# A change to a kernel

A Trainium2 kernel in raw Bass. Each change is traced through the code before it is run; then its result is given, and at the end why.

## The inputs

From the reference program:

~~~python
kernel_name = 'mk_xattn_ffn_d1_seqx_r2_26bdc1'
~~~

The reference program's inputs, by name, type and shape:

~~~text
x: float32 [8, 224, 512]
ctx_1024: float32 [8, 750, 512]
L0_xattn_wq: float32 [512, 512]
L0_xattn_bq: float32 [512]
L0_xattn_wk: float32 [512, 512]
L0_xattn_bk: float32 [512]
L0_xattn_wv: float32 [512, 512]
L0_xattn_bv: float32 [512]
L0_xattn_wo: float32 [512, 512]
L0_xattn_bo: float32 [512]
L0_ffn_w_gate: float32 [1408, 512]
L0_ffn_w_up: float32 [1408, 512]
L0_ffn_w_down: float32 [512, 1408]
~~~

## The kernel

This version passes the check below. Parts that the changes do not touch are left out, as marked.

~~~python
from contextlib import ExitStack
import concourse.bass as bass
from concourse import mybir
F32 = mybir.dt.float32
F32R = mybir.dt.float32r
ALU = mybir.AluOpType
ACT = mybir.ActivationFunctionType
AX = mybir.AxisListType
P = 128
B, SQ, D = 8, 224, 512
SK = 750
H = 16
DK = D // H
KC = D // P
HG = P // DK
G = H // HG
UNITS = B * G
STACK = 3 * DK + 2
QT = SQ // 2
KH = 376
K_HALVES = ((0, KH), (KH, SK - KH))
CH = 125
# ... lines 23 to 29 left out
SLICES = ((0, 512), (512, 512), (1024, 384))
W_ITEMS = 3 * FC
W_BATCH = (W_ITEMS - 1) // B
# ... lines 33 to 36 left out
EARLY_GROUPS, EARLY_ITEMS = 4, 16
# ... lines 38 to 43 left out
def wait(eng, sem, value):
    if not isinstance(value, int) or value > 0:
        eng.wait_ge(sem, value)
# ... lines 47 to 52 left out
def scale_att(nc, pool, t, att_lo, att_r, att_in, r_in, att_scaled):
    pool.wait_ge(att_in, t * 16 + 16)
# ... lines 55 to 66 left out
class Quantiser:
# ... lines 68 to 81 left out
    def scales(self, dve, n, slot, src, width, again=False):
        nb = width // BLK
        s = self.scale[:, slot, 0:nb]
        wait(dve, self.value_ready, n if again else n - 1)
        self.nc.vector.tensor_reduce(self.bmax[:, slot, 0:nb], by_block(src), axis=AX.X, op=ALU.max,
                                     apply_absolute_value=True).then_inc(self.bmax_ready, 1)
        wait(dve, self.bmax_ready, n + 1)
        self.nc.vector.tensor_scalar(s, self.bmax[:, slot, 0:nb], 1.0 / 6.0, TINY, ALU.mult, ALU.max
                                     ).then_inc(self.scale_ready, 1)
        wait(dve, self.scale_ready, n + 1)
        self.nc.vector.reciprocal(self.inv[:, slot, 0:nb], s).then_inc(self.inv_ready, 1)
        wait(dve, self.inv_ready, n + 1)
        self.nc.vector.tensor_scalar(self.ninv[:, slot, 0:nb], self.inv[:, slot, 0:nb], -DOWN, None,
                                     ALU.mult).then_inc(self.ninv_ready, 1)
    def ratios(self, pool, n, slot, src, width):
        wait(pool, self.ninv_ready, n + 1)
        wait(pool, self.value_ready, n)
# ... lines 99 to 101 left out
    def magnitudes(self, act, n, mag, width):
        wait(act, self.ratio_ready, n + 1)
        self.nc.scalar.activation(mag[:, 0:width], self.code[:, 0:width], ACT.Abs, scale=STEP
                                  ).then_inc(self.mag_ready, 1)
    def codes(self, dve, n, mag, width):
        code, mag = self.code[:, 0:width], mag[:, 0:width]
        wait(dve, self.mag_ready, n + 1)
        self.nc.vector.scalar_tensor_tensor(out=code, in0=mag, scalar=FLOOR, in1=code, op0=ALU.max,
                                            op1=ALU.add).then_inc(self.sum_ready, 1)
        wait(dve, self.sum_ready, n + 1)
        self.nc.vector.scalar_tensor_tensor(out=code, in0=mag, scalar=FLOOR, in1=code, op0=ALU.max,
                                            op1=ALU.subtract).then_inc(self.code_ready, 1)
    def values(self, pool, n, slot, dst, width, parts=None):
        wait(pool, self.code_ready, n + 1)
# ... lines 116 to 120 left out
def make_identity(pool, identity, ready, before=0):
    pool.memset(identity[:, :], 0.0).then_inc(ready, 1)
# ... lines 123 to 146 stand in the diff
        w_bank = ctx.enter_context(nc.psum_tensor("w_bank", [P, 512], F32))
        identity_ready, stack_ready = sem("identity_ready0"), sem("stack_ready")
        eps_ready = sem("eps_ready0")
        wq_loaded = [sem(f"wq_loaded{c}") for c in range(KC)]
        w_loaded = [None, sem("w_loaded1"), sem("w_loaded2")]
        wq_hi_ready, wq_lo_ready = sem("wq_hi_ready"), sem("wq_lo_ready")
        w_hi_ready, bq_loaded = sem("w_hi_ready"), sem("bq_loaded")
        x_loaded = [sem(f"x_loaded{i}") for i in range(X_SLOTS)]
        stats_ready, std_ready, rstd_ready, xn_ready = (
# ... lines 156 to 164 stand in the diff
        def _(sp):
            xv = x.rearrange("(b t p) d -> b p t d", t=2, p=QT)
            def load_x(b):
                wait(sp, xn_ready, 2 * (b - X_SLOTS + 1))
# ... lines 169 to 180 stand in the diff
            for b in range(B):
                if b + X_SLOTS < B:
                    load_x(b + X_SLOTS)
                if b == B - 1:
                    sp.wait_ge(item_copied, 1)
                    sp.dma_start(w_s[0], w_T[:, :, :]).then_inc(item_stored, 16)
                for groups in [(0, G)] if b < B - 1 else [(g, g + 1) for g in range(G)]:
                    sp.wait_ge(q_lo_ready, G * b + groups[1])
                    for hl, t in enumerate((qst_hi, qst_lo)):
# ... lines 190 to 212 stand in the diff
                act.wait_ge(stats_ready, 4 * b + 4)
                nc.scalar.activation(std[:, :], mv[:, :, 1], ACT.Sqrt, bias=eps[:, :]
                                     ).then_inc(std_ready, 1)
            def x_hi(b):
                for t in range(2):
                    act.wait_ge(xT_done, 2 * b + t + 1)
                    nc.scalar.activation(xT_hi[:, b % 2, :, t * QT:(t + 1) * QT],
                                         t_banks[t][:, 0:KC * QT].rearrange("p (c q) -> p c q", c=KC),
                                         ACT.Copy).then_inc(xT_hi_ready, 1)
            def weights_hi(b):
# ... lines 223 to 235 stand in the diff
            for b in range(B):
                if b + 2 < B:
                    norm(b + 2)
                if b + 1 < B:
                    x_hi(b + 1)
                if b == B - 1:
                    act.wait_ge(item_T, 1)
                    nc.scalar.activation(w_T[:, :, :], w_bank[:, :].rearrange("p (c q) -> p c q", c=KC), ACT.Copy
                                         ).then_inc(item_copied, 1)
                for g in range(G):
                    act.wait_ge(q_done, G * b + g + 1)
                    if g == 0:
                        wait(act, q_stored[b % 2], 32 * (b // 2))
                    nc.scalar.activation(qst_hi[:, b % 2, g, :], q_banks[g][:, 0:SQ], ACT.Identity,
                                         bias=bq_sb[:, g:g + 1]).then_inc(q_hi_ready, 1)
                if b < 4:
# ... lines 252 to 257 stand in the diff
                s = b % X_SLOTS
                dve.wait_ge(x_loaded[s], 16 * (b // X_SLOTS + 1))
                wait(dve, xn_ready, 2 * b)
# ... lines 261 to 268 left out
                wait(dve, xT_done, 2 * (b - 1))
                for t in range(2):
                    nc.vector.tensor_scalar(xn[:, b % 2, t, :], xt[:, s, t, :], mv[:, t, 0:1],
                                            rstd[:, t:t + 1], ALU.subtract, ALU.mult
                                            ).then_inc(xn_ready, 1)
            def x_lo(b):
                for t in range(2):
                    dve.wait_ge(xT_hi_ready, 2 * b + t + 1)
                    s = slice(t * QT, (t + 1) * QT)
                    nc.vector.tensor_tensor(
# ... lines 279 to 294 stand in the diff
            dve.wait_ge(bq_loaded, 16)
            for b in range(B):
                if b + 2 < B:
                    norm(b + 2)
                if b + 1 < B:
                    x_lo(b + 1)
                for g in range(G):
                    dve.wait_ge(q_hi_ready, G * b + g + 1)
                    nc.vector.scalar_tensor_tensor(
# ... lines 304 to 316 stand in the diff
                for t in range(2):
                    pe.wait_ge(xn_ready, 2 * b + t + 1)
                    wait(pe, xT_lo_ready, 2 * b + t - 1)
# ... lines 320 to 326 left out
            for b in range(B):
                if 1 < b + 1 < B:
                    turn_x(b + 1)
                if b == B - 1:
# ... lines 331 to 334 left out
                    last.then_inc(item_T, 1)
# ... lines 336 to 338 left out
                for g in range(G):
                    wait(pe, q_lo_ready, G * (b - 1) + g + 1)
# ... lines 341 to 350 left out
def unit_plan(g, last):
# ... lines 352 to 375 left out
    for op in main[:end]:
        plan.append(op)
        if op[0] in ("max", "scores"):
# ... lines 379 to 393 stand in the diff
        probs = sb("probs", [CH, HG, NCH * SQ])
        half_sum = sb("half_sum", [CH, HG, 3 * SQ])
        ones = sb("ones", [CH, DK])
# ... lines 397 to 402 left out
        wt = sb("wt1", [P, W_BATCH, 512])
        w_T = sb("w_T1", [P, 2, KC, P])
        quant = Quantiser(nc, sb, sem, "w", 512, 2)
        max_banks = ctx.enter_context(nc.psum_tensor("max_banks", [P, 2, 2, 512], F32))
        score_banks = [ctx.enter_context(nc.psum_tensor(f"score_bank{i}", [P, 512], F32))
                       for i in range(2)]
        max_turned = max_banks[0:4 * HG, 1, 1, KH:KH + QT]
# ... lines 410 to 417 stand in the diff
        first_k_stacked = [sem(f"first_k_stacked{j}") for j in range(HG)]
# ... lines 419 to 434 left out
        K_DMAS, Q_DMAS, M_DMAS = 3 * HG, 3, 2
# ... lines 436 to 441 stand in the diff
        def products_bank(g, last):
# ... lines 443 to 462 left out
        def _(sp):
            ctx_v = ctxT.rearrange("b (c p) s -> b p c s", p=P)
            sp.dma_start(bk_sb[:, :], bk).then_inc(bk_loaded, 16)
            def load_q(b, g):
                for r, hl in enumerate((0, 1, 0)):
                    src = q_s[hl, bass.ds(b, 1), g * P:(g + 1) * P, :].rearrange(
                        "b (j i) q -> i (b j) q", i=DK)
                    sp.dma_start(qstack[r * DK:(r + 1) * DK, g, :, :].bitcast(F32), src
                                 ).then_inc(q_stacked[g], 16)
# ... lines 472 to 478 stand in the diff
                for r in range(2):
                    dst = qstack[96 + r:97 + r, g, :, :].rearrange("o h (t q) -> o (h t) q", t=2)
                    sp.dma_start(dst.bitcast(F32), mrow[2 * HG * r:2 * HG * (r + 1), :].bitcast(F32)
                                 ).then_inc(m_stacked[g], 16)
            def load_items(b):
                sp.dma_start(wt[:, :, :], w_items[bass.ds(b * W_BATCH + 1, W_BATCH)].rearrange(
                    "n p c -> p n c")).then_inc(items_loaded, 16)
            def load_early(g):
                if g == 0:
                    sp.wait_ge(ctx_lo_ready, ctx_lo_count(B - 1, KC - 1))
                    sp.dma_start(wo_raw, woT.rearrange("(c p) n -> p c n", p=P)
                                 ).then_inc(wo_loaded, 16)
                    for k in range(2):
                        sp.wait_ge(att_stored[k], 64)
                    sp.dma_start(bv_sb[:, :], bv).then_inc(bv_loaded, 16)
                    sp.dma_start(att_lo[:, :, :].bitcast(F32), att_s[:, 0:P].rearrange(
                        "(c p) q -> p c q", p=P)).then_inc(att_in, 16)
                    sp.wait_ge(k_split, 2 * UNITS)
                    sp.wait_ge(v_ready, NCH * B)
                else:
                    if g == 1:
                        for k in range(2):
                            sp.wait_ge(att_stored[k], 64 * (B - 1))
# ... lines 502 to 510 left out
                    for k in (2 * g - 2, 2 * g - 1) if g < G - 1 else ():
                        first, end = W_GROUPS[k]
                        sp.dma_start(early_w[:, first:end].bitcast(F32),
                                     w_s[first:end].rearrange("n p c q -> p n c q")
                                     ).then_inc(ffw_loaded[k], 16)
            def store_att(bb, g, ready):
                sp.wait_ge(att_ready, ready)
                sp.dma_start(att_s[g * P:(g + 1) * P, bass.ds(bb, SQ)], att[:, g % 2, 0:SQ]
                             ).then_inc(att_stored[g % 2], 16)
# ... lines 520 to 525 stand in the diff
                if V == AHEAD - 1:
                    sp.wait_ge(mrow_ready, 1)
# ... lines 528 to 530 left out
            def batch(b, last):
                snap = (lambda v: v) if isinstance(b, int) else sp.snap
                next_b = snap(b + 1)
                items_used = snap(b * W_BATCH + W_BATCH)
                v = [{"scores": snap(b * (PAIRS * G) + PAIRS * g), "att": snap(b * G + g),
                      "k": snap(b * (2 * G) + (2 * (g + AHEAD) + 2)), "m": snap(b * G + (g + 2)),
                      "wT": [snap(b * W_BATCH + k + 1) for k in (2 * g - 2, 2 * g - 1)]}
# ... lines 538 to 544 stand in the diff
                    with_k = ("K", 0) in plans[g, last][1]
                    bb, gg = (b, g + AHEAD) if g == 0 else (next_b, g - 1)
                    if with_k:
                        wait(sp, scores_done, v[g]["scores"])
# ... lines 549 to 553 left out
                    for n, k in enumerate(k for kind, k in plans[g, last][1] if kind == "T"):
                        sp.wait_ge(wT_ready, v[g]["wT"][n])
                        sp.dma_start(w_s[bass.ds(b * W_BATCH + (k + 1), 1)].rearrange("n p c q -> p (n c) q"),
                                     w_T[:, k % 2]).then_inc(wT_stored[k % 2], 16)
# ... lines 558 to 568 left out
            batches(sp.Fori, batch)
            store_att((B - 1) * SQ, G - 1, UNITS)
# ... lines 571 to 576 stand in the diff
            pool.wait_ge(const_ready, 1)
            pool.memset(zeros[:, :], 0.0).then_inc(const_ready, 1)
# ... lines 579 to 585 stand in the diff
                                            ).then_inc(ctx_lo_ready, 1)
            def half_sums(b, h):
# ... lines 588 to 590 left out
            def full_sums(b, g, h):
# ... lines 592 to 599 left out
                                        ).then_inc(pool_added, 1)
                pool.wait_ge(pool_added, n + 2)
# ... lines 602 to 608 stand in the diff
                for h in range(HG):
                    half_sums(b, h)
                    quant.values(pool, b * W_BATCH + h, h % 2, wt[:, h, :], 512)
                    if h + 1 < W_BATCH:
                        quant.ratios(pool, b * W_BATCH + (h + 1), (h + 1) % 2, wt[:, h + 1, :], 512)
                if not last:
                    split_ctx(b + 1)
# ... lines 616 to 623 left out
        def _(act):
            def split_ctx(b):
                wait(act, ctx_loaded, b * 16)
                for c in range(KC):
                    nc.scalar.activation(ctx_hi[:, c, :], ctx_raw[:, c, :], ACT.Copy
                                         ).then_inc(ctx_hi_ready, 1)
            def k_hi(g, bank, hh):
                k0, keys = K_HALVES[hh]
                nc.scalar.activation(kT_hi[:, g % 2, k0:k0 + keys], side_banks[bank][:, 0:keys],
                                     ACT.Identity, bias=bk_sb[:, g:g + 1]).then_inc(k_hi_ready, 1)
            def take_products(before, g, b_stored, bank):
                act.wait_ge(pv_done, before + 1)
                wait(act, att_stored[g % 2], b_stored * 64 + 32 * (g // 2))
                nc.scalar.activation(att[:, g % 2, :], side_banks[bank][:, 0:2 * SQ], ACT.Copy
                                     ).then_inc(att_ready, 1)
# ... lines 639 to 645 stand in the diff
                    for j in range(HG):
                        act.wait_ge(first_k_stacked[j], 16 * K_DMAS // HG)
# ... lines 648 to 651 left out
            def batch(b, last):
                for g in range(G):
# ... lines 654 to 658 left out
                    for op, *at in plan:
                        if op == "scores":
                            h, cp = at
                            if cp == 0:
                                bb, gg = (b, g - 1) if g > 0 else (b - 1, G - 1)
                                if h < POOL_HEADS[gg]:
                                    wait(act, sums_ready, sums_count(bb, gg, h))
                                else:
                                    wait(act, dve_sums_ready, dve_sums_count(bb, gg, h))
                            act.wait_ge(scores_done, b * (G * PAIRS) + (PAIRS * g + HALF * h + cp + 1))
# ... lines 669 to 673 left out
                        elif op == "fill":
# ... lines 675 to 678 left out
                            if kind == "T":
                                wait(act, wT_stored[k % 2], b * 32 + 16 * (k // 2))
                                nc.scalar.activation(
                                    w_T[:, k % 2],
                                    side_banks[side(g, n, last)][:, :].rearrange("p (c q) -> p c q", c=KC),
                                    ACT.Copy).then_inc(wT_ready, 1)
# ... lines 685 to 696 left out
                    if g == 0 and not last:
                        act.wait_ge(piece_done, piece_number(b, 1, 0, last))
                        split_ctx(b + 1)
            batches(act.Fori, batch)
# ... lines 701 to 712 stand in the diff
                dve.wait_ge(tile_done, V * (2 * HG) + (2 * h + t + 1))
                nc.vector.reduce_max(mx[:, 2 * h + t:2 * h + t + 1], max_banks[0:QT, t, :, 0:KH],
                                     AX.XY).then_inc(max_ready, 1)
            def early_maxima(V, tiles):
                for n in tiles:
                    maximum(V, *divmod(n, 2))
# ... lines 719 to 734 left out
            def negate(V):
                dve.wait_ge(max_ready, V * (2 * HG) + 2 * HG)
                wait(dve, mT_done, V)
                nc.vector.tensor_tensor(neg[:, 0:2 * HG].bitcast(F32R), zeros[:, :], mx[:, :],
                                        ALU.subtract).then_inc(neg_hi_ready, 1)
                dve.wait_ge(neg_hi_ready, V + 1)
                nc.vector.scalar_tensor_tensor(out=neg[:, 2 * HG:4 * HG], in0=mx[:, :], scalar=-1.0,
                                               in1=neg[:, 0:2 * HG], op0=ALU.mult,
                                               op1=ALU.subtract).then_inc(neg_ready, 1)
            def k_lo(g, bank, hh, count):
                dve.wait_ge(k_hi_ready, count)
                k0, keys = K_HALVES[hh]
                nc.vector.scalar_tensor_tensor(out=kT_lo[:, g % 2, k0:k0 + keys],
                                               in0=side_banks[bank][:, 0:keys],
# ... lines 749 to 755 stand in the diff
                for hh in range(2):
                    k_lo(V, hh, hh, 2 * V + hh + 1)
# ... lines 758 to 799 left out
        def _(pe):
            def max_scores(V, g, h, t):
                wait(pe, max_ready, V * (2 * HG) + (2 * h + t - 1))
# ... lines 803 to 809 stand in the diff
                    pe.wait_ge(k_stacked[g], k_count)
# ... lines 811 to 813 left out
                if n < EARLY:
                    max_scores(V, g, *divmod(n, 2))
            def scores(b, g, h, cp):
                wait(pe, probs_ready, b * (G * PAIRS) + (PAIRS * g + HALF * h + cp - 1))
# ... lines 818 to 834 stand in the diff
                return split_products(nc, side_banks[bank][:, 0:keys], [
                    (wk_hi[:, c, g * P:(g + 1) * P], wk_lo[:, c, g * P:(g + 1) * P],
                     ctx_hi[:, c, k0:k0 + keys], ctx_lo[:, c, k0:k0 + keys])],
                    start=c == 0, stop=c == KC - 1)
            def project_v(n, bank, c):
                s = slice(n * CH, (n + 1) * CH)
                return split_products(nc, side_banks[bank][0:CH, :], [
                    (ctx_hi[:, c, s], ctx_lo[:, c, s], wv_hi[:, c, :], wv_lo[:, c, :])],
                    start=c == 0, stop=c == KC - 1)
            def turn_maxima(V):
                pe.wait_ge(neg_ready, V + 1)
                wait(pe, mrow_ready, V)
# ... lines 847 to 849 left out
            def first_keys(V, hh, c):
                if c == 0:
                    wait(pe, k_split, 2 * V + hh - 1)
# ... lines 853 to 870 left out
            def batch(b, last):
                for g in range(G):
# ... lines 873 to 881 left out
                    for op, *at in plan:
                        if op == "max":
                            max_scores(b * G + (g + 1), (g + 1) % G, *at)
                        elif op == "scores":
# ... lines 886 to 891 stand in the diff
                            bank = side(g, n, last)
                            if quarter == 0:
                                wait(pe, *left[bank])
# ... lines 895 to 914 left out
                    wait(pe, *left[bank])
# ... lines 916 to 948 left out
def feed_forward(nc, x, bo, att_s, w_s, x2_s, out, early_w, raw_buf, wo_raw, wo_loaded, w_loaded,
                 att_lo, bv_sb, att_in, bv_loaded, sums_s, recip_s, att_r, r_in, att_scaled):
    with ExitStack() as ctx:
        def sb(name, shape, dt=F32):
            return ctx.enter_context(nc.sbuf_tensor(name, shape, dt))
        def sem(name):
            return ctx.enter_context(nc.semaphore(name))
# ... lines 956 to 979 left out
        w_hi_ready, w_lo_ready = sem("ffw_hi_ready"), sem("ffw_lo_ready")
# ... lines 981 to 1026 left out
        def _(sp):
            def load_weights(k):
                first, end = W_GROUPS[k]
                sp.dma_start(lo_items(first, end).bitcast(F32),
                             w_s[first:end].rearrange("n p c q -> p n c q")
                             ).then_inc(w_loaded[k], 16)
            def load_att(rows):
                sp.dma_start(att_lo[:, :, :].bitcast(F32), att_s[:, bass.ds(rows, P)].rearrange(
                    "(c p) q -> p c q", p=P)).then_inc(att_in, 16)
                load_recips(sp, recip_s, att_r, rows, r_in)
            sp.dma_start(bo_sb[:, :], bo[None, :].to_broadcast((P, D))).then_inc(bo_loaded, 16)
# ... lines 1038 to 1042 left out
            def step(i, par):
# ... lines 1044 to 1058 left out
                if has_d(i):
                    sp.wait_ge(x2_stored, x2_rows_stored)
                    wait(sp, out_stored, out_bytes)
# ... lines 1062 to 1100 left out
        def _(act):
            act.wait_ge(wo_loaded, 16)
# ... lines 1103 to 1107 left out
            act.wait_ge(bv_loaded, 16)
            def attention_hi(t):
                act.wait_ge(att_scaled, t + 1)
                for c in range(KC):
                    nc.scalar.activation(att_hi[:, c, :], att_r[:, c, :], ACT.Identity,
                                         bias=bv_sb[:, c:c + 1]).then_inc(att_hi_ready, 1)
            def hi_of(group, bank, dst):
                act.wait_ge(T_done, group + 1)
                n = dst.shape[1]
                nc.scalar.activation(dst, t_banks[bank][:, 0:n * P].rearrange("p (c q) -> p c q", c=n),
                                     ACT.Copy).then_inc(T_hi_ready, 1)
# ... lines 1119 to 1127 left out
            def weights_hi(groups):
                for k in groups:
                    act.wait_ge(w_loaded[k], 16)
                    first, end = W_GROUPS[k]
                    nc.scalar.activation(w_hi[:, first:end], lo_items(first, end).bitcast(F32),
                                         ACT.Copy).then_inc(w_hi_ready, 1)
# ... lines 1134 to 1171 left out
        def _(dve):
            def output_weights_lo(chunks):
                for c in chunks:
                    dve.wait_ge(wo_hi_ready, c + 1)
                    nc.vector.tensor_tensor(wo_lo[:, c, :], wo_raw[:, c, :], wo_hi[:, c, :].bitcast(F32),
                                            ALU.subtract).then_inc(wo_lo_ready, 1)
            output_weights_lo((0, 1))
            dve.wait_ge(bv_loaded, 16)
            def attention_lo(t):
                for c in range(KC):
                    dve.wait_ge(att_hi_ready, t * KC + (c + 1))
                    nc.vector.scalar_tensor_tensor(
                        out=att_lo[:, c, :], in0=att_r[:, c, :],
                        scalar=bv_sb[:, c:c + 1], in1=att_hi[:, c, :].bitcast(F32),
                        op0=ALU.add, op1=ALU.subtract).then_inc(att_lo_ready, 1)
            def residual(i):
                dve.wait_ge(o_done, i + 3)
                dve.wait_ge(xb_ready, i + 3)
                wait(dve, x2_stored, i * 16 + 32)
# ... lines 1191 to 1209 left out
            def lo_of(group, bank, hi, lo):
                dve.wait_ge(T_hi_ready, group + 1)
                n = lo.shape[1]
                nc.vector.tensor_tensor(lo, t_banks[bank][:, 0:n * P].rearrange("p (c q) -> p c q", c=n),
                                        hi.bitcast(F32), ALU.subtract).then_inc(T_lo_ready, 1)
# ... lines 1215 to 1223 left out
            def weights_lo(groups):
                for k in groups:
                    dve.wait_ge(w_hi_ready, k + 1)
                    first, end = W_GROUPS[k]
                    lo = lo_items(first, end)
                    nc.vector.tensor_tensor(lo, lo.bitcast(F32), w_hi[:, first:end].bitcast(F32),
                                            ALU.subtract).then_inc(w_lo_ready, 1)
# ... lines 1231 to 1281 left out
        def _(pe):
# ... lines 1283 to 1287 left out
            def turn(group, bank, item, src, width):
                pe.wait_ge(quant.value_ready, item + 1)
                wait(pe, T_lo_ready, group - 1)
# ... lines 1291 to 1298 left out
            def gate_up(i, n):
                c0, width = SLICES[n]
                wait(pe, h_ready, i * 3 + (n + 2))
# ... lines 1302 to 1310 left out
            def step(i, par):
                if has_o(i):
                    wait(pe, x2_ready, i + 2)
# ... lines 1314 to 1334 left out
                if has_d(i):
                    wait(pe, out_ready, i)
# ... lines 1337 to 1346 left out
def bass_cross_attention_ffn(nc, x, ctxT, wqT, bq, wkT, bk, wvT, bv, woT, bo, w_items, out):
    with ExitStack() as ctx:
        q_s = nc.dram_tensor("q_s", [2, B, D, SQ], F32, kind="Internal").ap()
        att_s = nc.dram_tensor("att_s", [D, B * SQ], F32, kind="Internal").ap()
        sums_s = nc.dram_tensor("sums_s", [H, B * SQ], F32, kind="Internal").ap()
        recip_s = nc.dram_tensor("recip_s", [H, B * SQ], F32, kind="Internal").ap()
        w_s = nc.dram_tensor("w_s", [W_ITEMS, P, KC, P], F32, kind="Internal").ap()
        x2_s = nc.dram_tensor("x2_s", [B * SQ, D], F32, kind="Internal").ap()
        early_w = ctx.enter_context(nc.sbuf_tensor("early_w", [P, EARLY_ITEMS, KC, P], F32R))
        raw_buf = ctx.enter_context(nc.sbuf_tensor("raw_buf", [P, KC * SK], F32))
        wk_hi, wk_lo, wv_hi, wv_lo = [
            early_w[:, n * KC:(n + 1) * KC].rearrange("p k c q -> p k (c q)") for n in range(4)]
        ctx_raw = raw_buf[:, :].rearrange("p (c s) -> p c s", c=KC)
        wo_raw = raw_buf[:, 0:KC * D].rearrange("p (c n) -> p c n", c=KC)
        att_lo = ctx.enter_context(nc.sbuf_tensor("att_lo", [P, KC, P], F32R))
        att_r = ctx.enter_context(nc.sbuf_tensor("att_r", [P, KC, P], F32))
        bv_sb = ctx.enter_context(nc.sbuf_tensor("bv_sb", [P, KC], F32))
        wo_loaded, att_in, bv_loaded, r_in, att_scaled = [
            ctx.enter_context(nc.semaphore(name))
# ... lines 1366 to 1376 stand in the diff
                     att_lo, bv_sb, att_in, bv_loaded, sums_s, recip_s, att_r, r_in, att_scaled)
def kernel(**inputs):
# ... lines 1379 to 1386 left out
    w_items = np.concatenate([w[c0 // P:(c0 + width) // P] for c0, width in SLICES for w in w_gu]
# ... lines 1388 to 1405 left out
~~~

## The check

Each version is built for the chip and then run in the instruction-level simulator with its race detector on. The run must end, and the outputs must be finite and agree with the reference within bounds. A version can fail by a data race, a semaphore race, a deadlock, NaN or inf, wrong values, a read of memory that it has not written, or a refusal by the build. The simulator fills memory that was never written with NaN and refuses most reads of bytes that still belong to an earlier tile.

## Change 1, to the kernel above

~~~diff
--- before.py
+++ after.py
@@ -123,24 +123,25 @@
     pool.wait_ge(ready, before + 1)
     pool.affine_select(out=identity[:, :], in_=identity[:, :], compare_op=ALU.not_equal, fill=1.0,
                        base=0, pattern=[[-1, P]], channel_multiplier=1).then_inc(ready, 1)
-def prepare(nc, x, wqT, bq, wkT, wvT, w_items, wk_hi, wk_lo, wv_hi, wv_lo, q_s, w_s, kstack, qstack,
-            ctxT, ctx_raw):
+def prepare(nc, x, wqT, bq, wkT, wvT, w_items, wk_hi, wk_lo, wv_hi, wv_lo, q_s, w_s, early_kstack,
+            ctxT, ctx_raw, ctx_hi, ctx_lo, ctx_hi_ready, ctx_lo_ready, q_stored, item_stored):
     with ExitStack() as ctx:
         def sb(name, shape, dt=F32):
             return ctx.enter_context(nc.sbuf_tensor(name, shape, dt))
         def sem(name):
             return ctx.enter_context(nc.semaphore(name))
         X_SLOTS = 3
-        wraw = sb("wraw", [P, 3, KC, D])
+        qst_hi, qst_lo = sb("qst_hi", [P, 2, G, SQ], F32R), sb("qst_lo", [P, 2, G, SQ], F32R)
+        w_T = sb("w_T0", [P, KC, P])
+        wraw_kv, wraw_q = sb("wraw_kv", [P, 2, KC, D]), sb("wraw_q", [P, KC, D])
         wq_hi, wq_lo = sb("wq_hi", [P, KC, D], F32R), sb("wq_lo", [P, KC, D], F32R)
         bq_sb = sb("bq_sb", [P, G])
         xt, xn = sb("xt", [QT, X_SLOTS, 2, D]), sb("xn", [QT, 2, 2, D])
         st, mv = sb("st", [QT, 2, 6]), sb("mv", [QT, 2, 2])
         std, rstd = sb("std", [QT, 2]), sb("rstd", [QT, 2])
         xT_hi, xT_lo = sb("xT_hi", [P, 2, KC, SQ], F32R), sb("xT_lo", [P, 2, KC, SQ], F32R)
-        qst_hi, qst_lo = sb("qst_hi", [P, 2, G, SQ], F32R), sb("qst_lo", [P, 2, G, SQ], F32R)
         identity, eps = sb("identity0", [P, P]), sb("eps0", [QT, 1])
-        wt, w_T = sb("wt0", [P, 512]), sb("w_T0", [P, KC, P])
+        wt = sb("wt0", [P, 512])
         quant = Quantiser(nc, sb, sem, "w0", 512, 1)
         t_banks = [ctx.enter_context(nc.psum_tensor(f"t_bank0{i}", [P, 512], F32)) for i in range(2)]
         q_banks = [ctx.enter_context(nc.psum_tensor(f"q_bank{i}", [P, 512], F32)) for i in range(4)]
@@ -156,9 +157,7 @@
             sem("stats_ready"), sem("std_ready"), sem("rstd_ready"), sem("xn_ready"))
         xT_done, xT_hi_ready, xT_lo_ready = sem("xT_done"), sem("xT_hi_ready"), sem("xT_lo_ready")
         q_done, q_hi_ready, q_lo_ready = sem("q_done"), sem("q_hi_ready"), sem("q_lo_ready")
-        q_stored = [sem("q_stored0"), sem("q_stored1")]
-        item_loaded, item_T, item_copied, item_stored = (sem("item_loaded0"), sem("item_T0"),
-                                                         sem("item_copied0"), sem("item_stored0"))
+        item_loaded, item_T, item_copied = sem("item_loaded0"), sem("item_T0"), sem("item_copied0")
         first_ctx_loaded = sem("first_ctx_loaded")
         block = ctx.enter_context(nc.Block())
         @block.sync
@@ -169,12 +168,12 @@
                 sp.dma_start(xt[:, b % X_SLOTS], xv[b]).then_inc(x_loaded[b % X_SLOTS], 16)
             load_x(0)
             for c in range(KC):
-                sp.dma_start(wraw[:, 0, c], wqT[c * P:(c + 1) * P, :]).then_inc(wq_loaded[c], 16)
+                sp.dma_start(wraw_q[:, c], wqT[c * P:(c + 1) * P, :]).then_inc(wq_loaded[c], 16)
             sp.dma_start(bq_sb[:, :], bq).then_inc(bq_loaded, 16)
             load_x(1)
             load_x(2)
             for k, w in ((1, wkT), (2, wvT)):
-                sp.dma_start(wraw[:, k], w.rearrange("(c p) n -> p c n", p=P)).then_inc(w_loaded[k], 16)
+                sp.dma_start(wraw_kv[:, k - 1], w.rearrange("(c p) n -> p c n", p=P)).then_inc(w_loaded[k], 16)
             sp.dma_start(wt[:, :], w_items[0]).then_inc(item_loaded, 16)
             sp.dma_start(ctx_raw[:, :, :], ctxT[0].rearrange("(c p) s -> p c s", p=P)
                          ).then_inc(first_ctx_loaded, 16)
@@ -190,23 +189,32 @@
                         sp.dma_start(q_s[hl, b, groups[0] * P:groups[1] * P].rearrange(
                             "(g p) q -> p g q", p=P), t[:, b % 2, groups[0]:groups[1]].bitcast(F32)
                                      ).then_inc(q_stored[b % 2], 16)
-            sp.wait_ge(item_stored, 16)
-            sp.wait_ge(first_ctx_loaded, 16)
-            sp.wait_ge(q_stored[0], 32 * (B // 2))
-            sp.wait_ge(q_stored[1], 32 * (B // 2 - 1) + 32 * G)
         @block.gpsimd
         def _(pool):
             pool.memset(eps[:, :], EPS).then_inc(eps_ready, 1)
             pool.wait_ge(eps_ready, 1)
             make_identity(pool, identity, identity_ready)
             pool.wait_ge(identity_ready, 2)
-            for g in range(G):
+            for g in range(G // 2):
                 for h in range(HG):
                     wait(pool, stack_ready, g * HG + h)
-                    pool.memset(kstack[96:STACK, g, h, :].bitcast(F32), 1.0).then_inc(stack_ready, 1)
-            pool.wait_ge(stack_ready, G * HG)
+                    pool.memset(early_kstack[96:STACK, g, h, :].bitcast(F32), 1.0).then_inc(stack_ready, 1)
+            pool.wait_ge(stack_ready, G // 2 * HG)
+            def weights_lo(n):
+                k, c = divmod(n, KC)
+                pool.wait_ge(w_hi_ready, n + 1)
+                nc.gpsimd.tensor_tensor((wk_lo, wv_lo)[k][:, c, :], wraw_kv[:, k, c],
+                                        (wk_hi, wv_hi)[k][:, c, :].bitcast(F32), ALU.subtract)
+            for n in range(KC + 2):
+                weights_lo(n)
             quant.ratios(pool, 0, 0, wt[:, :], 512)
+            for n in range(KC + 2, 2 * KC):
+                weights_lo(n)
             quant.values(pool, 0, 0, wt[:, :], 512)
+            for c in (0, 2):
+                pool.wait_ge(ctx_hi_ready, c + 1)
+                nc.gpsimd.tensor_tensor(ctx_lo[:, c, :], ctx_raw[:, c, :], ctx_hi[:, c, :].bitcast(F32),
+                                        ALU.subtract).then_inc(ctx_lo_ready, 1)
         @block.scalar
         def _(act):
             def norm(b):
@@ -223,13 +231,13 @@
                 for n in (2 * b, 2 * b + 1):
                     k, c = divmod(n, KC)
                     act.wait_ge(w_loaded[k + 1], 16)
-                    nc.scalar.activation((wk_hi, wv_hi)[k][:, c, :], wraw[:, k + 1, c], ACT.Copy
+                    nc.scalar.activation((wk_hi, wv_hi)[k][:, c, :], wraw_kv[:, k, c], ACT.Copy
                                          ).then_inc(w_hi_ready, 1)
             act.wait_ge(eps_ready, 1)
             norm(0)
             for c in range(KC):
                 act.wait_ge(wq_loaded[c], 16)
-                nc.scalar.activation(wq_hi[:, c], wraw[:, 0, c], ACT.Copy).then_inc(wq_hi_ready, 1)
+                nc.scalar.activation(wq_hi[:, c], wraw_q[:, c], ACT.Copy).then_inc(wq_hi_ready, 1)
             x_hi(0)
             norm(1)
             act.wait_ge(bq_loaded, 16)
@@ -252,6 +260,11 @@
                     weights_hi(b)
                 if b == 3:
                     quant.magnitudes(act, 0, wt[:, :], 512)
+                if b == B - 2:
+                    act.wait_ge(first_ctx_loaded, 16)
+                    for c in range(KC):
+                        nc.scalar.activation(ctx_hi[:, c, :], ctx_raw[:, c, :], ACT.Copy
+                                             ).then_inc(ctx_hi_ready, 1)
         @block.vector
         def _(dve):
             def norm(b):
@@ -279,16 +292,10 @@
                         xT_lo[:, b % 2, :, s],
                         t_banks[t][:, 0:KC * QT].rearrange("p (c q) -> p c q", c=KC),
                         xT_hi[:, b % 2, :, s].bitcast(F32), ALU.subtract).then_inc(xT_lo_ready, 1)
-            def weights_lo(b):
-                for n in (2 * b, 2 * b + 1):
-                    k, c = divmod(n, KC)
-                    dve.wait_ge(w_hi_ready, n + 1)
-                    nc.vector.tensor_tensor((wk_lo, wv_lo)[k][:, c, :], wraw[:, k + 1, c],
-                                            (wk_hi, wv_hi)[k][:, c, :].bitcast(F32), ALU.subtract)
             norm(0)
             for c in range(KC):
                 dve.wait_ge(wq_hi_ready, c + 1)
-                nc.vector.tensor_tensor(wq_lo[:, c], wraw[:, 0, c], wq_hi[:, c].bitcast(F32),
+                nc.vector.tensor_tensor(wq_lo[:, c], wraw_q[:, c], wq_hi[:, c].bitcast(F32),
                                         ALU.subtract).then_inc(wq_lo_ready, 1)
             x_lo(0)
             norm(1)
@@ -304,13 +311,15 @@
                         out=qst_lo[:, b % 2, g, :], in0=q_banks[g][:, 0:SQ], scalar=bq_sb[:, g:g + 1],
                         in1=qst_hi[:, b % 2, g, :].bitcast(F32), op0=ALU.add, op1=ALU.subtract
                     ).then_inc(q_lo_ready, 1)
-                if b < 4:
-                    weights_lo(b)
                 if b == 2:
                     dve.wait_ge(item_loaded, 16)
                     quant.scales(dve, 0, 0, wt[:, :], 512)
                 if b == 4:
                     quant.codes(dve, 0, wt[:, :], 512)
+            for c in (1, 3):
+                dve.wait_ge(ctx_hi_ready, c + 1)
+                nc.vector.tensor_tensor(ctx_lo[:, c, :], ctx_raw[:, c, :], ctx_hi[:, c, :].bitcast(F32),
+                                        ALU.subtract)
         @block.tensor
         def _(pe):
             def turn_x(b):
@@ -379,15 +388,16 @@
             plan += fills[slot * len(fills) // slots:(slot + 1) * len(fills) // slots]
             slot += 1
     return plan + main[end:], pieces
-def attend(nc, ctxT, bk, q_s, w_items, w_s, att_s, wk_hi, wk_lo, wv_hi, wv_lo, kstack, qstack,
-           ctx_raw, woT, early_w, wo_raw, wo_loaded, ffw_loaded, bv, att_lo, bv_sb, att_in, bv_loaded,
+def attend(nc, ctxT, bk, q_s, w_items, w_s, att_s, wk_hi, wk_lo, wv_hi, wv_lo, early_kstack, qstack,
+           ctx_hi, ctx_lo, ctx_hi_ready, ctx_lo_ready, q_stored, item_stored, ctx_raw, woT, early_w,
+           wo_raw, wo_loaded, ffw_loaded, bv, att_lo, bv_sb, att_in, bv_loaded,
            sums_s, recip_s, att_r, r_in, att_scaled):
     with ExitStack() as ctx:
         def sb(name, shape, dt=F32):
             return ctx.enter_context(nc.sbuf_tensor(name, shape, dt))
         def sem(name):
             return ctx.enter_context(nc.semaphore(name))
-        ctx_hi, ctx_lo = sb("ctx_hi", [P, KC, SK], F32R), sb("ctx_lo", [P, KC, SK], F32R)
+        late_kstack = sb("late_kstack", [STACK, G // 2, HG, SK], F32R)
         kT_hi, kT_lo = sb("kT_hi", [P, 2, SK], F32R), sb("kT_lo", [P, 2, SK], F32R)
         bk_sb = sb("bk_sb", [P, G])
         v_sb = sb("v_sb", [CH, NCH, D])
@@ -410,8 +420,7 @@
         side_banks = [ctx.enter_context(nc.psum_tensor(f"side_bank{i}", [P, 512], F32))
                       for i in range(2)]
         const_ready, bk_loaded = sem("const_ready"), sem("bk_loaded")
-        ctx_loaded, ctx_hi_ready = sem("ctx_loaded"), sem("ctx_hi_ready")
-        ctx_lo_ready, first_odd_ready = sem("ctx_lo_ready"), sem("first_odd_ready")
+        ctx_loaded, ones_ready = sem("ctx_loaded"), sem("ones_ready")
         piece_done, k_hi_ready, k_split, v_ready = (sem("piece_done"), sem("k_hi_ready"),
                                                     sem("k_split"), sem("v_ready"))
         k_stacked = [sem(f"k_stacked{i}") for i in range(G)]
@@ -436,6 +445,8 @@
         AHEAD = 3
         FIRST_PIECES = 2 * AHEAD
         plans = {(g, last): unit_plan(g, last) for g in range(G) for last in (False, True)}
+        def kstack(g):
+            return (early_kstack, late_kstack)[g // 2][:, g % 2]
         def side(g, n, last):
             before = sum(len(plans[i, last][1]) + 1 for i in range(g))
             return (before + n) % 2
@@ -472,7 +483,7 @@
             def stack_k(g, by_head=None):
                 for j in range(HG):
                     for r, part in enumerate((kT_hi, kT_hi, kT_lo)):
-                        sp.dma_start(kstack[r * DK:(r + 1) * DK, g, j, :].bitcast(F32),
+                        sp.dma_start(kstack(g)[r * DK:(r + 1) * DK, j, :].bitcast(F32),
                                      part[j * DK:(j + 1) * DK, g % 2, :].bitcast(F32)
                                      ).then_inc(by_head[j] if by_head else k_stacked[g], 16)
             def stack_m(g):
@@ -520,6 +531,8 @@
                 sp.dma_start(sums_s[g * HG:(g + 1) * HG, bass.ds(bb, SQ)], att[0:P:DK, g % 2, SQ:2 * SQ]
                              ).then_inc(att_stored[g % 2], 16)
             load_items(0)
+            sp.wait_ge(q_stored[0], 32 * (B // 2))
+            sp.wait_ge(q_stored[1], 32 * (B // 2 - 1) + 32 * G)
             for V in range(AHEAD):
                 load_q(0, V)
             for V in range(AHEAD):
@@ -538,7 +551,6 @@
                      for g in range(G)]
                 if not last:
                     sp.wait_ge(ctx_lo_ready, snap(ctx_lo_count(b, KC - 1)))
-                    sp.wait_ge(first_odd_ready, KC // 2)
                     sp.dma_start(ctx_raw[:, :, :], ctx_v[bass.ds(next_b, 1)].rearrange(
                         "b p c s -> p (b c) s")).then_inc(ctx_loaded, 16)
                 for g in range(G):
@@ -571,6 +583,7 @@
             for k in range(2):
                 sp.wait_ge(att_stored[k], 32 * UNITS // 2)
                 sp.wait_ge(wT_stored[k], 16 * B * W_BATCH // 2)
+            sp.wait_ge(item_stored, 16)
         @block.gpsimd
         def _(pool):
             pool.memset(ones[:, :], 1.0).then_inc(const_ready, 1)
@@ -579,7 +592,7 @@
             pool.wait_ge(const_ready, 2)
             make_identity(pool, identity, const_ready, 2)
             def split_ctx(b):
-                for c in (0, 2) if isinstance(b, int) and b == 0 else range(KC):
+                for c in range(KC):
                     pool.wait_ge(ctx_hi_ready, b * KC + (c + 1))
                     nc.gpsimd.tensor_tensor(ctx_lo[:, c, :], ctx_raw[:, c, :],
                                             ctx_hi[:, c, :].bitcast(F32), ALU.subtract
@@ -602,7 +615,14 @@
                 nc.gpsimd.tensor_tensor(half_sum[:, h, 0:SQ], half_sum[:, h, 0:SQ],
                                         half_sum[:, h, SQ:2 * SQ], ALU.add).then_inc(sums_ready, 1)
             pool.wait_ge(const_ready, 4)
-            split_ctx(0)
+            pool.wait_ge(q_stored[0], 32 * (B // 2))
+            pool.wait_ge(q_stored[1], 32 * (B // 2 - 1) + 32 * G)
+            pool.wait_ge(item_stored, 16)
+            for g in range(G // 2):
+                for h in range(HG):
+                    wait(pool, ones_ready, g * HG + h)
+                    pool.memset(late_kstack[96:STACK, g, h, :].bitcast(F32), 1.0).then_inc(ones_ready, 1)
+            pool.wait_ge(ones_ready, G // 2 * HG)
             def batch(b, last):
                 quant.ratios(pool, b * W_BATCH, 0, wt[:, 0, :], 512)
                 wait(pool, pv_done, b * G)
@@ -639,7 +659,6 @@
             def row_of_maxima(V):
                 act.wait_ge(mT_done, V + 1)
                 nc.scalar.activation(mrow[:, :], max_turned, ACT.Copy).then_inc(mrow_ready, 1)
-            split_ctx(0)
             act.wait_ge(bk_loaded, 16)
             for V in range(AHEAD):
                 if V >= 2:
@@ -701,12 +720,6 @@
             take_products(UNITS - 1, G - 1, B - 1, products_bank(G - 1, True))
         @block.vector
         def _(dve):
-            def split_first_ctx():
-                for c in (1, 3):
-                    dve.wait_ge(ctx_hi_ready, c + 1)
-                    nc.vector.tensor_tensor(ctx_lo[:, c, :], ctx_raw[:, c, :],
-                                            ctx_hi[:, c, :].bitcast(F32), ALU.subtract
-                                            ).then_inc(first_odd_ready, 1)
             def maximum(V, h, t):
                 if h == 0 and t == 0:
                     wait(dve, neg_ready, V)
@@ -749,7 +762,6 @@
                                                scalar=bk_sb[:, g:g + 1],
                                                in1=kT_hi[:, g % 2, k0:k0 + keys].bitcast(F32),
                                                op0=ALU.add, op1=ALU.subtract).then_inc(k_split, 1)
-            split_first_ctx()
             dve.wait_ge(bk_loaded, 16)
             dve.wait_ge(const_ready, 2)
             for V in range(AHEAD - 1):
@@ -803,7 +815,7 @@
                 for s, k0 in enumerate((0, SK - KH)):
                     last = nc.tensor.matmul(max_banks[0:QT, t, s, 0:KH],
                                             qstack[0:96, g, h, t * QT:(t + 1) * QT],
-                                            kstack[0:96, g, h, k0:k0 + KH], start=True, stop=True)
+                                            kstack(g)[0:96, h, k0:k0 + KH], start=True, stop=True)
                 last.then_inc(tile_done, 1)
             def early_max_scores(V, g, k_count, q_count, n):
                 if n == 0:
@@ -818,17 +830,12 @@
                 for k in range(2):
                     c = 2 * cp + k
                     last = nc.tensor.matmul(score_banks[(HALF * h + cp) % 2][0:CH, k * SQ:(k + 1) * SQ],
-                                            kstack[0:STACK, g, h, c * CH:(c + 1) * CH],
+                                            kstack(g)[0:STACK, h, c * CH:(c + 1) * CH],
                                             qstack[0:STACK, g, h, :],
                                             start=True, stop=True)
                 last.then_inc(scores_done, 1)
             def context_ready(b, c):
-                if isinstance(b, int) and b == 0:
-                    if c % 2:
-                        pe.wait_ge(first_odd_ready, c // 2 + 1)
-                    else:
-                        pe.wait_ge(ctx_lo_ready, c // 2 + 1)
-                else:
+                if not isinstance(b, int) or b > 0:
                     pe.wait_ge(ctx_lo_ready, ctx_lo_count(b, c))
             def project_k(g, bank, hh, c):
                 k0, keys = K_HALVES[hh]
@@ -886,6 +893,8 @@
                             h, cp = at
                             if h == 0 and cp == 0:
                                 pe.wait_ge(m_stacked[g], b * (16 * M_DMAS) + 16 * M_DMAS)
+                            if isinstance(b, int) and b == 0 and g == 2 and h == 0 and cp == 0:
+                                pe.wait_ge(ones_ready, G // 2 * HG)
                             scores(b, g, h, cp)
                         elif op == "fill":
                             n, kind, k, quarter = at
@@ -1366,11 +1375,18 @@
             for name in ("wo_loaded", "att_in", "bv_loaded", "r_in", "att_scaled")]
         ffw_loaded = [ctx.enter_context(nc.semaphore(f"ffw_loaded{i}")) for i in range(len(W_GROUPS))]
         with ExitStack() as kept:
-            kstack = kept.enter_context(nc.sbuf_tensor("kstack", [STACK, G, HG, SK], F32R))
+            early_kstack = kept.enter_context(nc.sbuf_tensor("early_kstack", [STACK, G // 2, HG, SK], F32R))
+            ctx_hi = kept.enter_context(nc.sbuf_tensor("ctx_hi", [P, KC, SK], F32R))
+            ctx_lo = kept.enter_context(nc.sbuf_tensor("ctx_lo", [P, KC, SK], F32R))
+            ctx_hi_ready, ctx_lo_ready, q_stored0, q_stored1, item_stored = [
+                kept.enter_context(nc.semaphore(name))
+                for name in ("ctx_hi_ready", "ctx_lo_ready", "q_stored0", "q_stored1", "item_stored0")]
             qstack = kept.enter_context(nc.sbuf_tensor("qstack", [STACK, G, HG, SQ], F32R))
-            prepare(nc, x, wqT, bq, wkT, wvT, w_items, wk_hi, wk_lo, wv_hi, wv_lo, q_s, w_s, kstack,
-                    qstack, ctxT, ctx_raw)
-            attend(nc, ctxT, bk, q_s, w_items, w_s, att_s, wk_hi, wk_lo, wv_hi, wv_lo, kstack, qstack,
+            prepare(nc, x, wqT, bq, wkT, wvT, w_items, wk_hi, wk_lo, wv_hi, wv_lo, q_s, w_s, early_kstack,
+                    ctxT, ctx_raw, ctx_hi, ctx_lo, ctx_hi_ready, ctx_lo_ready, (q_stored0, q_stored1),
+                    item_stored)
+            attend(nc, ctxT, bk, q_s, w_items, w_s, att_s, wk_hi, wk_lo, wv_hi, wv_lo, early_kstack, qstack,
+                   ctx_hi, ctx_lo, ctx_hi_ready, ctx_lo_ready, (q_stored0, q_stored1), item_stored,
                    ctx_raw, woT, early_w, wo_raw, wo_loaded, ffw_loaded, bv, att_lo, bv_sb, att_in,
                    bv_loaded, sums_s, recip_s, att_r, r_in, att_scaled)
         feed_forward(nc, x, bo, att_s, w_s, x2_s, out, early_w, raw_buf, wo_raw, wo_loaded, ffw_loaded,
~~~

### Trace

**Step 1. The hunks, in order.**
- `prepare` signature: `kstack`, `qstack` out. In come `early_kstack`, `ctx_hi`, `ctx_lo`, two ctx semaphores, `q_stored`, `item_stored`.
- Allocation: `qst_hi`, `qst_lo`, `w_T` become the first tensors. `wraw` splits into `wraw_kv` and `wraw_q`.
- Sync: the four final waits go.
- Pool in `prepare`: ones rows only for `early_kstack`; all eight `weights_lo`; ctx chunks 0 and 2.
- Scalar: `ctx_hi` for batch 0 at `b == B - 2`. Vector: `weights_lo` out, ctx chunks 1 and 3 at the end.
- `attend`: `late_kstack` is allocated first; `kstack(g)`, `ones_ready`; `first_odd_ready` out.
- Sync in `attend`: q waits before `load_q`, `item_stored` at the end.
- Pool in `attend`: q and item waits, then late ones rows.
- Tensor: `kstack(g)` operands, a wait on `ones_ready`, no ctx wait for batch 0.
- Top level: new kept tensors and semaphores.

**Step 2. Space.** HG = 4, G = 4, KC = 4. The old `kstack` took 4·4·750·4 = 48000 bytes per partition. Now `early_kstack` takes 24000 and `ctx_hi`, `ctx_lo` 12000 each, again 48000. In `prepare`, `wraw` was 24576 bytes; the split is 16384 + 8192. In `attend`, 24000 of ctx leaves and 24000 of `late_kstack` enters. Both peaks are unchanged, and all three sizes are multiples of 32.

**Step 3. Prepare, Pool against Scalar: can it lock?** Scalar's `weights_hi(b)` gives `w_hi_ready` 2, 4, 6, 8 for b = 0..3. Pool's n = 0..5 needs up to 6, met at b = 2. `quant.ratios` needs Vector's `scales`, issued at b = 2 with no Pool input except item 0 value waits of at most 0. Then n = 6, 7 need 7 and 8, from `weights_hi(3)`, which stands before `quant.magnitudes` at b = 3. Magnitudes need `ratio_ready`, which Pool gives before n = 6. `values` needs `code_ready` from Vector at b = 4, which needs Scalar's b = 3 work. No cycle. The tensor engine's item turn at b = 7 follows.

**Step 4. Operands.** Pool's subtraction reads and writes SBUF only, fp32 into F32R, the form that `split_ctx` already uses. `wraw_kv[:, k, c]` holds wkT for k = 0 and wvT for k = 1, from `wraw_kv[:, k - 1]`. `w_loaded[k + 1]` is awaited by Scalar before the hi copy, and Pool follows it through `w_hi_ready`.

**Step 5. Batch 0 context.** Scalar waits `first_ctx_loaded` 16 and makes four chunks, `ctx_hi_ready` 4. Pool takes chunks 0, 2 at counts 1, 3; Vector takes 1, 3 at counts 2, 4. Vector's writes carry no increment. The reader in `attend` therefore relies on the end of the Block. The earlier `weights_lo` on Vector also carried none while the tensor engine read `wk_lo` in the next Block, and SBUF tensors were reused across it, so the Block end must join the compute engines.

**Step 6. Counts carried over.** Pool gives `ctx_lo_ready` 2 for batch 0, as before (chunks 0 and 2). `ctx_lo_count` is left out, but its domain is unchanged. Batch 1: Scalar takes `ctx_hi_ready` to 5..8; Pool waits `1 * KC + c + 1` = 5..8. The reload of `ctx_raw` waits for `ctx_lo_ready`; Vector's odd readers ended in the previous Block, which replaces `first_odd_ready`.

**Step 7. The q stores, outstanding across the Block.** `q_stored[0]` receives 4 batches × 32 = 128 = `32 * (B // 2)`. `q_stored[1]` receives 3 × 32 + 4 × 32 = 224, the value awaited. Both are totals, so no partial count can meet them. Sync waits before `load_q` reads `q_s`.

**Step 8. Which bytes do those stores still read?** From the base of `prepare`: `qst_hi` 0–7168, `qst_lo` 7168–14336, `w_T` 14336–16384. If `attend` starts at the same base, `late_kstack` covers 0–24000. Ones, zeros, identity, `kT_hi` and the rest start at 24000 or above, over buffers whose input DMAs were all awaited by an engine. So only `late_kstack` writers matter.

**Step 9. Late writers.** Pool's memset touches partitions 96–97 after both q waits and `item_stored` 16. Sync's `stack_k(2)` writes late index 0, bytes 0–12000, after Sync's own q waits; it does not meet `w_T`. `stack_k(3)` writes index 1, bytes 12000–24000, over `w_T`. Sync waits `item_stored` only at its end. Is the item store ordered before it? The store was issued earlier on the same queue, but the Trainium skill's DMA page says that a queue does not order two DMAs.

**Step 10. Following that.** `stack_k(3)` belongs to batch 0, g = 0 (`g + AHEAD`), and its key count is 2·3 + 2 = 8 on `k_split`. The eighth split is Vector's, behind Scalar's `k_hi` and the second K piece. Unit 0 also runs the quantiser: item 0 is turned in unit 1, so its ratios, magnitudes and codes pass through all three engines in unit 0. Pool issues `quant.ratios` only after `item_stored`. If Scalar's magnitudes or Vector's codes for item 0 precede the second K split, the order is closed. The fill order and Vector's batch body are left out. This remains a possible race that the printed lines do not establish. In time, the store is long finished.

**Step 11. The stored item in DRAM.** `load_early` may read `w_s[0]` in the last batch, before Sync's final `item_stored` wait. Sync has by then waited for `wT_ready`, which follows Pool's quantised values, and Pool waited for `item_stored` first. Ordered.

**Step 12. Ones rows.** For g = 0, 1 they are written in `prepare`. For g = 2, 3 Pool makes 2·4 = 8 increments; the tensor engine waits `ones_ready` 8 at b = 0, g = 2, before the first `kstack(2)[0:STACK]`. `max_scores` reads only rows 0:96, so its early reads of unit 2 need no ones. Pool reaches the memsets without any tensor-engine dependence. The view `[:, g % 2]` is `[STACK, HG, SK]`, and the new indices match it.

**Step 13. Weighing.** Space, counts and the split context close. The riskiest access is `stack_k(3)` over `w_T`, whose closing wait is Pool's `pool.wait_ge(item_stored, 16)` through the quantiser chain, partly in unseen lines. The forecast is a pass, with a data race on those bytes as the main alternative.

Verdict before the run: it passes the check (chance of passing: 66 in 100).

### Result

The version passed the check. It also gave the right result on a Trainium2 chip.

## Why change 1 passed

A near version failed with a data race:

~~~text
RaceCondition: Single-core race (core 0)
WRITE(ones) without proper synchronization with prior op READ(qst_hi) that updates q_stored1 to 144, but this WRITE only waited on q_stored1 >= 96. The prior op is SDMA packets on HWDGE queue of SP (qSPDynamicHW) engines 0,1,2,3,4,5,6,7,8,9,10,11,12,13,14,15 (#34 on engine 0).
Prior Instruction I-101 :  SP DMACopy wait:S[q_lo_ready]>=30 out=[dt.float32@q_s_set+831488:[[224, 128], [1, 224]]] in=[dt.float32@qst_hi_set+1120:[[1792, 128], [1, 224]]] queue=qSPDynamicHW mode=Copy oob_is_err=True cce_op=AluOpType.bypass single_packet=False ant_dge_precooked=True  update:S[q_stored1]+=16
[cut]
~~~

From that version to this one:

~~~diff
--- before.py
+++ after.py
@@ -132,4 +132,6 @@
             return ctx.enter_context(nc.semaphore(name))
         X_SLOTS = 3
+        qst_hi, qst_lo = sb("qst_hi", [P, 2, G, SQ], F32R), sb("qst_lo", [P, 2, G, SQ], F32R)
+        w_T = sb("w_T0", [P, KC, P])
         wraw_kv, wraw_q = sb("wraw_kv", [P, 2, KC, D]), sb("wraw_q", [P, KC, D])
         wq_hi, wq_lo = sb("wq_hi", [P, KC, D], F32R), sb("wq_lo", [P, KC, D], F32R)
@@ -139,7 +141,6 @@
         std, rstd = sb("std", [QT, 2]), sb("rstd", [QT, 2])
         xT_hi, xT_lo = sb("xT_hi", [P, 2, KC, SQ], F32R), sb("xT_lo", [P, 2, KC, SQ], F32R)
-        qst_hi, qst_lo = sb("qst_hi", [P, 2, G, SQ], F32R), sb("qst_lo", [P, 2, G, SQ], F32R)
         identity, eps = sb("identity0", [P, P]), sb("eps0", [QT, 1])
-        wt, w_T = sb("wt0", [P, 512]), sb("w_T0", [P, KC, P])
+        wt = sb("wt0", [P, 512])
         quant = Quantiser(nc, sb, sem, "w0", 512, 1)
         t_banks = [ctx.enter_context(nc.psum_tensor(f"t_bank0{i}", [P, 512], F32)) for i in range(2)]
@@ -615,4 +616,7 @@
                                         half_sum[:, h, SQ:2 * SQ], ALU.add).then_inc(sums_ready, 1)
             pool.wait_ge(const_ready, 4)
+            pool.wait_ge(q_stored[0], 32 * (B // 2))
+            pool.wait_ge(q_stored[1], 32 * (B // 2 - 1) + 32 * G)
+            pool.wait_ge(item_stored, 16)
             for g in range(G // 2):
                 for h in range(HG):
~~~

The change lets the last q stores and the item store run past the end of `prepare`'s Block by dropping Sync's final waits. Their SBUF sources can be reused by `attend` while the DMA still reads them.

The near version broke there. `qst_hi` lay later in `prepare`, and `pool.memset(ones[:, :], 1.0)`, Pool's first write in `attend`, overlapped it. The message names that write against the store that takes q_stored1 to 144, with only 96 known. Recounted: three batches give 96; in the last batch group 0 adds 32, and group 1's hi store makes 144. Its wait, 30, is 4·7 + 2.

This version allocates `qst_hi`, `qst_lo`, `w_T` first: bytes 0 to 16384 from `prepare`'s base. `attend` puts `late_kstack`, 24000 bytes, first, so `ones` no longer lies over them. That placement cures the named pair, since `ones` is still written before any q wait.

Pool's waits for 128, 224 and `item_stored` 16 then guard its memsets of `late_kstack`; Sync's q waits guard `stack_k`. 128 and 224 are the full totals. The rule, from the message and the DMA skill page: a source is free once the DMA's full completion count is awaited; its issue does not show it, nor, for a write by another engine such as Pool's memset, does its place on a queue alone.

The trace in hindsight. The forecast was right. Steps 7 to 9 decided it: full totals, `late_kstack` over all three sources, and writers behind waits. 

Step 10 left `stack_k(3)` over `w_T` open, since the fill order and Vector's batch body are left out. The clean run settles that the detector found no unordered pair there, but does not show which line orders it. Step 5's reliance on the Block end for Vector's uncounted `ctx_lo` writes rested partly on inference; this run agrees with it. Step 6 did not see `ctx_lo_count`, and step 11 leaned on unseen tensor-engine lines. The chip run gave right values, which does not prove either order for every timing.

To carry over. When a change lets DMA stores outlive the Block that issued them, lay their source buffers against the next phase's allocations, and check that every writer over those bytes, including an initial memset, follows a wait for the stores' full count.
